# A change to a kernel

A Trainium2 kernel in raw Bass. Each change is traced through the code before it is run; then its result is given, and at the end why.

## The inputs

From the reference program:

~~~python
kernel_name = 'mk_metaformer_d1_conv_nhwc768_r4_23c597'
~~~

The reference program's inputs, by name, type and shape:

~~~text
x: float32 [2, 48, 48, 192]
L0_conv_registers: float32 [16, 192]
L0_conv_qkv_w: float32 [576, 192]
L0_conv_qkv_b: float32 [576]
L0_conv_out_w: float32 [192, 192]
L0_conv_out_b: float32 [192]
L0_ffn_gate_w: float32 [16, 192]
L0_ffn_w1: float32 [16, 512, 192]
L0_ffn_w2: float32 [16, 192, 512]
L0_ffn_w3: float32 [16, 512, 192]
L0_ffn_sw1: float32 [1024, 192]
L0_ffn_sw2: float32 [192, 1024]
L0_ffn_sw3: float32 [1024, 192]
~~~

## The kernel

This version passes the check below. Parts that the changes do not touch are left out, as marked.

~~~python
import itertools
import concourse.bass as bass
from concourse import mybir
from contextlib import ExitStack
def metaformer_block(nc, x, kv_reg_t, wqk, bqk, wv, bv, wo, bo, gate_t, w13a, w13b, w2, sw13, sw2,
                     ident, tri, mask_q, mask_k, token_ids, iota_e, iota_s, list_init, out):
    f32, bf16, i32 = mybir.dt.float32, mybir.dt.bfloat16, mybir.dt.int32
    ALU, ACT, AX = mybir.AluOpType, mybir.ActivationFunctionType, mybir.AxisListType
    ds = bass.ds
    D, SIDE, NB = 192, 48, 12
    BAND = 8 * SIDE
    T = NB * BAND
    NT = T // 128
    QR, QC, HALO = 8, 16, 3
    KR, MC, WC = QR + 2 * HALO, QC + 2 * HALO, 8 + 2 * HALO
    NREG, H, E = 16, 12, 16
    NWIN = KR * WC
    NKEY = NWIN + NREG
    CHUNK = (7 * WC, 7 * WC + NREG)
    NMASK = 330
    PADT = HALO * SIDE
    COL0 = [min(max(8 * j - HALO, 0), SIDE - WC) for j in range(6)]
    MASK0 = [min(max(QC * c - HALO, 0), SIDE - MC) for c in range(3)]
    EDGE = (0, 1, 5)
    EX, INTER = 16, 512
    SINTER = 1024
    SLOTS = 2 * T // 128 + EX
    V8, AHEAD = 8, 7
    USED = (2 * T - EX) // 128 + EX
    RING = 4
    XW = 256
    NBATCH = 3 * NT
    ctx = ExitStack()
    with ctx:
        def sem(name):
            return ctx.enter_context(nc.semaphore(name))
        def sems(name, n):
            return [sem(f"{name}{i}") for i in range(n)]
        v_dram = nc.dram_tensor("v_dram", (T + 2 * PADT, H * 32), f32).ap()
        xn_dram = nc.dram_tensor("xn_dram", (T + 128, XW), f32).ap()
        xt_dram = nc.dram_tensor("xt_dram", (D, T), f32).ap()
        acc_dram = nc.dram_tensor("acc_dram", (T + 128, D), f32).ap()
        list_dram = nc.dram_tensor("list_dram", (128 * SLOTS, 2), i32).ap()
        top = nc.sbuf_usable_end // 64 * 64 - 128
        cursor = [(nc.sbuf_base + 63) // 64 * 64]
        def place(name, shape, dt, at=None):
            size = 2 if dt == bf16 else 4
            for n in shape[1:]:
                size *= n
            size = (size + 31) // 32 * 32
            where = cursor[0] if at is None else at[0]
            t = nc.alloc_sbuf_tensor_at(name, shape, dt, offset=where)
            if at is None:
                cursor[0] += size
            else:
                at[0] += size
            return t
        gate_sb = place("gate_sb", [96, 2, E], f32)
# ... lines 59 to 63 left out
        logits = place("logits", [128, NT, E], f32)
# ... lines 65 to 80 left out
        nmax = place("nmax", [128, 2, 4], f32, at)
# ... lines 82 to 89 left out
        x2 = place("x2", [128, 3, D], f32, at)
        b_st = place("b_st", [128, 6], f32, at)
        b_mv = place("b_mv", [128, 2], f32, at)
        b_ve = place("b_ve", [128, 1], f32, at)
        b_rs = place("b_rs", [128, 1], f32, at)
        minus_half = place("minus_half", [128, 3], f32, at)
        xn2 = place("xn2", [128, 3, XW], f32, at)
        xn2T = place("xn2T", [96, 3, 2, 128], f32, at)
# ... lines 98 to 157 left out
        ps = ctx.enter_context(nc.psum_tensor("ps", [128, 8, 512], f32))
# ... lines 159 to 190 left out
        b_nm = sem("b_nm")
# ... lines 192 to 201 left out
        b_x2 = sem("b_x2")
        b_var = sem("b_var")
        b_pow = sem("b_pow")
        b_xn2 = sem("b_xn2")
        b_xTps = sem("b_xTps")
        b_xT = sem("b_xT")
        b_gps = sem("b_gps")
        b_lg = sem("b_lg")
        b_x2st = sems("b_x2st", 3)
        b_xn2st = sems("b_xn2st", 3)
# ... lines 212 to 252 left out
        CONSTS, ATTN = 19, 33
        def patch(dram, i, c, w):
            return dram[ds(i * BAND, BAND), :].rearrange("(r c) d -> r c d", c=SIDE)[
                :, QC * c:QC * (c + 1), 0:w]
        def turns(eng, n, body, last=None, apart=1):
            for j in range(apart):
                body(j)
            with eng.Fori(apart, n - 1 if last else n) as j:
                body(j)
            if last:
                last(n - 1)
        def head_of(b, r):
            return 2 * r + b if b < 2 else (8, 10, 9, 11)[r]
        def copies_by(batch):
            on_dve = batch + 1 - (batch + 1) // 3
            return on_dve, 2 * (batch + 1) - on_dve
        block = ctx.enter_context(nc.Block())
        @block.sync
        def _(sp):
            def load_band(n):
                if n >= 2:
                    sp.wait_ge(a_norm, n - 1)
                sp.dma_start(a_x[:, n % 2, :, :], x[n * BAND:(n + 1) * BAND, :].rearrange(
                    "(s p) d -> p s d", p=128)).then_inc(a_xld[n % 2], 16)
            load_band(0)
            load_band(1)
            for dst, src in ((ident_sb, ident), (wv_sb, wv), (bv_sb, bv), (reg_t, kv_reg_t)):
                sp.dma_start(dst[:], src).then_inc(s_const, 16)
            wide_w = wqk.rearrange("p c j x -> p c (j x)")
            for g, lo, hi, at0 in ((0, 0, 128, 0), (1, 128, 192, 0), (1, 128, 192, 64),
                                   (2, 192, 320, 0), (3, 320, 384, 0), (3, 320, 384, 64)):
                sp.dma_start(w_qk[:, :, g, at0:at0 + hi - lo], wide_w[:, :, lo:hi]).then_inc(s_const, 16)
            for g, at0, lo, hi, j in ((0, 0, 0, 96, 0), (0, 96, 0, 32, 1), (1, 0, 32, 96, 1), (1, 64, 32, 96, 1),
                                      (2, 0, 0, 96, 2), (2, 96, 0, 32, 3), (3, 0, 32, 96, 3), (3, 64, 32, 96, 3)):
                sp.dma_start(b_qk[at0:at0 + hi - lo, g:g + 1], bqk[lo:hi, j:j + 1], allow_slow_non_contiguous=True).then_inc(s_const, 16)
            sp.dma_start(iotae_sb[:], iota_e).then_inc(s_const, 16)
            for dst, src in ((bo_sb, bo), (gate_sb, gate_t), (tri_sb, tri.bitcast(bf16)), (ids_sb, token_ids),
                             (iotas_sb, iota_s)):
                sp.dma_start(dst[:], src).then_inc(s_attn, 16)
# ... lines 292 to 309 left out
            def store_v(n):
                sp.wait_ge(a_vev, 3 * n + 3)
                sp.dma_start(v_dram[PADT + n * BAND:PADT + (n + 1) * BAND, :].rearrange("(s p) d -> p s d", p=128),
                             a_v[:, n % 2, :, :]).then_inc(a_vst[n % 2], 16)
            def tile_in(m):
                i, c = m // 3, m % 3
                if m < 3:
                    sp.wait_ge(r_vin, 96)
                    sp.wait_ge(s_pad, 64)
                else:
                    sp.wait_ge(b_V, 12 * (m - 3) + 12)
                for n in range(min(i + 2, NB)):
                    sp.wait_ge(a_vst[n % 2], 16 * (n // 2 + 1))
                rows = v_dram[i * BAND:i * BAND + KR * SIDE, :].rearrange("(r c) d -> r c d", c=SIDE)
                for p in range(2):
                    c0 = COL0[2 * c + p]
                    for k in range(2):
                        sp.dma_start(vst[0:7 * WC, c, p, k, :], rows[7 * k:7 * k + 7, c0:c0 + WC, :]
                                     ).then_inc(b_vld[c], 16)
                if m >= 3:
                    sp.wait_ge(b_xb, m - 2)
                sp.dma_start(x_p[:, c, :], patch(x, i, c, D)).then_inc(b_xld[c], 16)
            def tile_out(m):
                i, c = m // 3, m % 3
                sp.wait_ge(b_x2, m + 1)
                sp.dma_start(patch(acc_dram, i, c, D), x2[:, c, :]).then_inc(b_x2st[c], 16)
                sp.wait_ge(b_xn2, 2 * m + 2)
                sp.dma_start(patch(xn_dram, i, c, XW), xn2[:, c, :]).then_inc(b_xn2st[c], 16)
                sp.wait_ge(b_xT, m + 1)
                sp.dma_start(xt_dram.rearrange("(k p) t -> p k t", k=2)[:, :, 128 * m:128 * (m + 1)],
                             xn2T[:, c, :, :]).then_inc(b_xTst[c], 16)
            for n in range(2, NB):
                load_band(n)
# ... lines 343 to 349 left out
                if 4 <= n < 7:
                    tile_in(n - 4)
            store_v(NB - 2)
            store_v(NB - 1)
            sp.wait_ge(b_S, 8)
            sp.dma_start(sw13a_sb[0:96, :, :], sw13[:, 0, :, :]).then_inc(c_w, 16)
            sp.dma_start(sw13a_sb[96:128, :, :], sw13[0:32, 1, :, :]).then_inc(c_w, 16)
            for k in range(2):
                sp.dma_start(sw13b_sb[64 * k:64 * (k + 1), :], sw13[32:96, 1, k, :]).then_inc(c_w, 16)
            sp.dma_start(sw2_sb[:], sw2).then_inc(c_w, 16)
            for m in range(3, NT):
                tile_in(m)
                tile_out(m - 3)
            for m in range(NT - 3, NT):
                tile_out(m)
            sp.wait_ge(b_lg, NT)
            for c in range(3):
                sp.wait_ge(b_x2st[c], 16 * NB)
                sp.wait_ge(b_xn2st[c], 16 * NB)
                sp.wait_ge(b_xTst[c], 16 * NB)
            def load_x(n):
                tokens = ds(n * BAND, BAND)
                sp.dma_start(c_x[:, n % 2, 0, :], xt_dram[0:128, tokens]).then_inc(c_xld[n % 2], 16)
                for k in range(2):
                    sp.dma_start(c_x[64 * k:64 * (k + 1), n % 2, 1, :],
                                 xt_dram[128:192, tokens]).then_inc(c_xld[n % 2], 16)
            NW = 2 * (NB - EX // 2)
            def load_w13(j):
                if j >= RING:
                    sp.wait_ge(d_a, j - RING + 1)
                    sp.wait_ge(d_b, j - RING + 1)
                e = sp.value_load(slot_expert[0:1, j:j + 1], min_val=0, max_val=EX - 1)
                sp.dma_start(w13r[:, j % RING, 0:2, :], w13a[:, ds(e, 1), :, :].squeeze(1)).then_inc(d_up[j % RING], 16)
                sp.dma_start(w13r[:, j % RING, 2, :], w13b[:, ds(e, 1), :].squeeze(1)).then_inc(d_up[j % RING], 16)
            def c_band(n):
# ... lines 385 to 390 left out
                if 2 * n >= NW:
                    at0 = 2 * n - NW
                    sp.dma_start(w2_sb[:, at0:at0 + 2, :, :], w2[:, at0:at0 + 2, :, :]).then_inc(d_down, 16)
                for s in range(3):
                    sp.wait_ge(c_z, 3 * n + s + 1)
# ... lines 396 to 410 left out
        def _(pool):
            nc.gpsimd.memset(minus_half[:], -0.5).then_inc(s_half, 1)
            pool.wait_ge(s_half, 1)
            def root_a(n):
                pool.wait_ge(a_var, n + 1)
                nc.gpsimd.tensor_tensor(a_rs[:, :], a_ve[:, :], minus_half[:, :], ALU.pow).then_inc(a_pow, 1)
            nc.gpsimd.memset(reg_v[:, :], 1.0).then_inc(s_ones, 1)
            nc.gpsimd.memset(a_v[:, :, :, :], 1.0).then_inc(s_ones, 1)
            root_a(0)
            nc.gpsimd.memset(zeros[:], 0.0).then_inc(s_zero, 1)
            pool.wait_ge(s_zero, 1)
            pool.wait_ge(a_pow, 1)
            nc.gpsimd.memset(vst[96:128, :, :, :, :], 0.0).then_inc(s_kpad, 1)
            pool.wait_ge(s_kpad, 1)
            for at0 in (0, PADT + T):
                nc.gpsimd.memset(k_T[:, :, at0:at0 + PADT], 0.0).then_inc(s_kpad, 1)
            root_a(1)
            nc.gpsimd.memset(wo_sb[:, :, :], 0.0).then_inc(s_wo, 1)
            nc.gpsimd.memset(o_n[:, :, :, :], 0.0).then_inc(s_wo, 1)
            for n in range(2, NB):
                root_a(n)
            def stage_tile(m):
                c = m % 3
                pool.wait_ge(b_xld[c], 16 * (m // 3) + 16)
                if m >= 3:
                    pool.wait_ge(b_x2, m - 2)
                nc.gpsimd.tensor_tensor(xb[:, c, :], x_p[:, c, :], bo_sb[:, :], ALU.add).then_inc(b_xb, 1)
            def root(m):
                pool.wait_ge(b_var, m + 1)
                nc.gpsimd.tensor_tensor(b_rs[:, :], b_ve[:, :], minus_half[:, 0:1], ALU.pow).then_inc(b_pow, 1)
            def normalize_o(m):
                pool.wait_ge(b_ors, m + 1)
                pool.wait_ge(b_oT, 2 * m)
                raw = o_raw[:, :, :].rearrange("p (b q) d -> p b q d", b=3)
                rs = o_rs[:, :].rearrange("p (b q) -> p b q", b=3)
                for b in range(3):
                    nc.gpsimd.tensor_tensor(o_n[:, b // 2, :, 16 * (b % 2):16 * (b % 2) + 16], raw[:, b, :, 0:16],
                                            rs[:, b, :].unsqueeze(2).broadcast_to([128, 4, 16]),
                                            ALU.mult).then_inc(b_on, 1)
            pool.wait_ge(s_attn, 16 * ATTN)
            for m in range(NT + 2):
                if m < NT:
                    stage_tile(m)
                if m >= 2:
                    root(m - 2)
                if 1 <= m <= NT:
                    normalize_o(m - 1)
            pool.wait_ge(r_done, 1)
            pool.wait_ge(l_init, 16)
            def scatter(j):
                for u in range(2):
                    n = 2 * j + u
                    pool.wait_ge(l_sc[u], 32 * j)
                    nc.gpsimd.tensor_copy(idx_stage[:, u, :], pair_idx[:, ds(n, 1), :].squeeze(1)).then_inc(l_cp, 1)
                    nc.gpsimd.tensor_copy(pair_stage[:, u, :, :].rearrange("p a b -> p (a b)"),
                                          pair_val[:, ds(n, 1), :, :].rearrange("p n a b -> p (n a b)")
                                          ).then_inc(l_cp, 1)
                    pool.wait_ge(l_cp, 2 * n + 2)
                    pool.sem_inc(passed_pool, 1)
                    for k in range(2):
                        nc.gpsimd.indirect_dma_start(
                            list_dram, bass.IndirectOffsetOnAxis(ap=idx_stage[:, u, k:k + 1], axis=0),
                            pair_stage[:, u, k, :], None).then_inc(l_sc[u], 16)
            turns(pool, NT // 2, scatter)
            for u in range(2):
                pool.wait_ge(l_sc[u], 32 * NT // 2)
            pool.dma_start(lists[:, :, :].rearrange("p s w -> p (s w)"),
                           list_dram.rearrange("(p s) w -> p (s w)", p=128)).then_inc(l_back, 16)
            pool.wait_ge(l_back, 16)
            def gather(j):
                if j >= V8:
                    pool.wait_ge(d_xTps, j - V8 + 1)
                pool.sem_inc(passed_pool, 1)
                nc.gpsimd.indirect_dma_start(xg[:, j % V8, :], None, xn_dram, bass.IndirectOffsetOnAxis(
                    ap=lists[:, j, 0:1], axis=0)).then_inc(d_g[j % V8], 16)
            def add_rows(j):
                pool.wait_ge(d_y, j + 1)
                if j:
                    pool.wait_ge(d_sc, 16 * j)
                pool.sem_inc(passed_pool, 1)
                nc.gpsimd.indirect_dma_start(acc_dram, bass.IndirectOffsetOnAxis(
                    ap=lists[:, j, 0:1], axis=0), ys[:, j % V8, :], None,
                    compute_op=ALU.add).then_inc(d_sc, 16)
            for j in range(AHEAD):
                gather(j)
            pool.wait_ge(c_acc, 48 * NB)
            for j in range(USED):
                add_rows(j)
# ... lines 499 to 501 left out
        def _(act):
            act.wait_ge(s_const, 16 * CONSTS)
            act.wait_ge(s_bq, 1)
            def xnT_out(n):
                act.wait_ge(a_xTps, n + 1)
                nc.scalar.copy(a_xnT[:, n % 2, :, :], ps[0:96, 0:2, 0:BAND]).then_inc(a_xnTev, 1)
            def q_out(n, k, bank):
                return nc.scalar.activation(
                    q_T[:, k, n * BAND:(n + 1) * BAND].rearrange("p (c r x) -> p r c x", c=SIDE // 8, x=8),
                    ps[:, bank, 0:BAND].rearrange("p (r c x) -> p r c x", c=SIDE // 8, x=8), ACT.Identity,
                    bias=q_bias[:, k:k + 1], scale=q_scale[:, k:k + 1])
            xnT_out(0)
            for n in range(NB):
                act.wait_ge(a_gps, 4 * n + 1)
                q_out(n, 0, 2)
                q_out(n, 1, 2).then_inc(a_qev, 1)
                act.wait_ge(a_gps, 4 * n + 3)
                q_out(n, 2, 4).then_inc(a_qev, 1)
                if n + 1 < NB:
                    xnT_out(n + 1)
                act.wait_ge(a_gps, 4 * n + 4)
                nc.scalar.activation(k_T[:, 1, PADT + n * BAND:PADT + (n + 1) * BAND], ps[:, 5, 0:BAND],
                                     ACT.Identity, bias=b_qk[:, 3:4]).then_inc(a_qev, 1)
                if 6 <= n < 10:
                    r = n - 6
                    act.wait_ge(s_attn, 16 * ATTN)
                    nc.scalar.copy(mask_qs[32 * r:32 * r + 24, :].rearrange("p (c r x) -> p r c x", c=2, x=8),
                                   mask_qn[32 * r:32 * r + 24, :].rearrange("p (r c x) -> p r c x", c=2, x=8)
                                   ).then_inc(s_mq, 1)
            def exps(batch):
                for r in range(4):
                    act.wait_ge(b_nm, 2 * batch + r // 2 + 1)
                    if batch >= 2:
                        act.wait_ge(b_T, 2 * batch - 2)
                    nc.scalar.activation(probs[:, batch % 2, r, :], ps[:, r, 0:NKEY], ACT.Exp,
                                         bias=nmax[:, batch % 2, r:r + 1]).then_inc(b_exp, 1)
            def probsT_out(batch, half):
                act.wait_ge(b_T, 2 * batch + half + 1)
                if batch >= 2:
                    act.wait_ge(b_V, 4 * batch - 4)
                nc.scalar.copy(probsT[0:CHUNK[1], batch % 2, half, :], ps[0:CHUNK[1], 4 + half, :]).then_inc(b_TcA, 1)
            def xT_out(m):
                act.wait_ge(b_xTps, m + 1)
                if m >= 3:
                    act.wait_ge(b_xTst[m % 3], 16 * (m // 3))
                nc.scalar.copy(xn2T[:, m % 3, :, :], ps[0:96, 7, 0:256]).then_inc(b_xT, 1)
            for turn in range(NBATCH + 9):
                if turn % 3 == 2 and 0 <= turn // 3 - 2 < NT:
                    xT_out(turn // 3 - 2)
                if turn < NBATCH:
                    exps(turn)
                if 1 <= turn <= NBATCH:
                    if (turn - 1) % 3 == 2:
                        probsT_out(turn - 1, 0)
                    probsT_out(turn - 1, 1)
            act.wait_ge(r_sub, 1)
            nc.scalar.activation(rt[1][:], rt[0][:], ACT.Exp).then_inc(r_exp, 1)
            def silus(n):
                for q in range(8 * n, 8 * n + 8):
                    act.wait_ge(c_a, q + 1)
                    if q >= 2:
                        act.wait_ge(c_h, q - 1)
                    nc.scalar.activation(s_sg[:, q % 2, :], ps[:, 2 * (q % 3), 0:BAND], ACT.Silu).then_inc(c_silu, 1)
            def xT_out(j):
                act.wait_ge(d_xTps, j + 1)
                if j >= 2:
                    act.wait_ge(d_a, j - 1)
                    act.wait_ge(d_b, j - 1)
                nc.scalar.copy(xa[:, j % 2, :], ps[:, 4 + j % 2, 0:XW]).then_inc(d_xTev, 1)
            def d_silus(j):
                act.wait_ge(d_a, j + 1)
                if j >= 2:
                    act.wait_ge(d_h, j - 1)
                nc.scalar.activation(m_sg[:, j % 2, :], ps[:, 2 * (j % 2), :], ACT.Silu).then_inc(d_silu, 1)
            for n in range(NB):
                silus(n)
            xT_out(0)
            for j in range(USED):
                if j + 1 < USED:
                    xT_out(j + 1)
                d_silus(j)
        @block.vector
        def _(dve):
            steps = [0]
            def step(ins):
                ins.then_inc(dve_s, 1)
                steps[0] += 1
                dve.wait_ge(dve_s, steps[0])
# ... lines 590 to 595 left out
            nc.vector.tensor_scalar(q_bias[:, 0:2], q_scale[:, 0:2], b_qk[:, 0:1], None, ALU.mult)
            nc.vector.tensor_scalar(q_bias[:, 2:3], q_scale[:, 2:3], b_qk[:, 1:2], None, ALU.mult).then_inc(s_bq, 1)
            def stats(n):
                dve.wait_ge(a_xld[n % 2], 16 * (n // 2) + 16)
                for s in range(3):
                    ins = nc.vector.bn_stats(a_st[:, s, :], a_x[:, n % 2, s, :])
                step(ins)
                dve.sem_inc(passed_dve, 1)
                for s in range(3):
                    ins = nc.vector.bn_aggr(a_mv[:, s, :], a_st[:, s, :])
                step(ins)
                nc.vector.tensor_scalar(a_ve[:, :], a_mv[:, :, 1], 1e-6, None, ALU.add).then_inc(a_var, 1)
            def normalize(n):
                dve.wait_ge(a_pow, n + 1)
                if n >= 2:
                    dve.wait_ge(a_xTps, n - 1)
                for s in range(3):
                    ins = nc.vector.tensor_scalar(a_xn[:, n % 2, s, :], a_x[:, n % 2, s, :], a_mv[:, s, 0:1],
                                                  a_rs[:, s:s + 1], ALU.subtract, ALU.mult)
                ins.then_inc(a_norm, 1)
            def v_add(n, s):
                w = 3 * n + s
                dve.wait_ge(a_vps, w + 1)
                nc.vector.tensor_tensor(a_v[:, n % 2, s, :].rearrange("p (h x) -> p h x", x=32)[:, :, 0:16],
                                        ps[:, 6 + w % 2, 0:D].rearrange("p (h d) -> p h d", d=16),
                                        bv_sb[:, :].rearrange("p (h d) -> p h d", d=16), ALU.add).then_inc(a_vev, 1)
# ... lines 622 to 625 left out
            for g in range(2):
                nc.vector.tensor_scalar(k_reg[:, g, :], ps[:, 6, NREG * g:NREG * (g + 1)], b_qk[:, 2 + g:3 + g], None,
                                        ALU.add).then_inc(r_k, 1)
            nc.vector.tensor_tensor(reg_v[:, :].rearrange("p (h x) -> p h x", x=32)[:, :, 0:16],
                                    ps[0:NREG, 7, 0:D].rearrange("p (h d) -> p h d", d=16),
                                    bv_sb[0:NREG, :].rearrange("p (h d) -> p h d", d=16), ALU.add).then_inc(r_v, 2)
            for n in range(NB):
# ... lines 633 to 637 left out
                    stats(n + 1)
                    normalize(n + 1)
                dve.wait_ge(a_gps, 4 * n + 2)
                nc.vector.tensor_scalar(k_T[:, 0, PADT + n * BAND:PADT + (n + 1) * BAND], ps[:, 3, 0:BAND],
                                        b_qk[:, 2:3], None, ALU.add).then_inc(a_kev, 1)
                v_add(n, 2)
            dve.wait_ge(a_qev, 3 * NB)
            nc.vector.memset(ps[:, 4:6, :], 0.0).then_inc(s_tz, 1)
            def maxima(batch):
                dve.wait_ge(b_S, 8 * batch + 8)
                if batch >= 2:
                    dve.wait_ge(b_exp, 4 * batch - 4)
                for half in range(2):
                    nc.vector.tensor_reduce(nmax[:, batch % 2, 2 * half:2 * half + 2],
                                            ps[:, 2 * half:2 * half + 2, 0:NKEY], AX.X, ALU.max,
                                            negate=True).then_inc(b_nm, 1)
            def probsT_out(batch):
                dve.wait_ge(b_T, 2 * batch + 1)
                if batch >= 2:
                    dve.wait_ge(b_V, 4 * batch - 4)
                nc.vector.tensor_copy(probsT[0:CHUNK[1], batch % 2, 0, :], ps[0:CHUNK[1], 4, :]).then_inc(b_TcD, 1)
            def o_turn(m):
                dve.wait_ge(b_V, 12 * m + 12)
                if m:
                    dve.wait_ge(b_on, 3 * m)
                nc.vector.transpose(o_raw[:, :, :].rearrange("p h x -> p (h x)"), ps[:, 6, 0:3 * 128]).then_inc(b_oraw, 1)
            def o_sums(m):
                dve.wait_ge(b_oraw, m + 1)
                nc.vector.reciprocal(o_rs[:, :], o_raw[:, :, 16]).then_inc(b_ors, 1)
            def o_back(m):
                dve.wait_ge(b_on, 3 * m + 3)
                dve.wait_ge(b_Pps, m)
                for a in range(2):
                    nc.vector.transpose(oT[:, a, :].rearrange("p (r h x) -> p h r x", h=2, x=8),
                                        o_n[:, a, :, :].rearrange("p q x -> p (q x)").rearrange(
                                            "p (h r x) -> p h r x", h=2, x=8)).then_inc(b_oT, 1)
            def add_x(m):
                c = m % 3
                dve.wait_ge(b_Pps, m + 1)
                dve.wait_ge(b_xb, m + 1)
                if m >= 3:
                    dve.wait_ge(b_x2st[c], 16 * (m // 3))
                nc.vector.tensor_tensor(x2[:, c, :], ps[:, 7, 0:D], xb[:, c, :], ALU.add).then_inc(b_x2, 1)
            def row_stats(m):
                dve.wait_ge(b_x2, m + 1)
                step(nc.vector.bn_stats(b_st[:, :], x2[:, m % 3, :]))
                dve.sem_inc(passed_dve, 1)
                step(nc.vector.bn_aggr(b_mv[:, :], b_st[:, :]))
                nc.vector.tensor_scalar(b_ve[:, :], b_mv[:, 1:2], 1e-5, None, ALU.add).then_inc(b_var, 1)
            def row_norm(m):
                c = m % 3
                dve.wait_ge(b_pow, m + 1)
                if m >= 3:
                    dve.wait_ge(b_xn2st[c], 16 * (m // 3))
                for lo, hi, at0 in ((0, D, 0), (128, D, D)):
                    nc.vector.tensor_scalar(xn2[:, c, at0:at0 + hi - lo], x2[:, c, lo:hi], b_mv[:, 0:1],
                                            b_rs[:, 0:1], ALU.subtract, ALU.mult).then_inc(b_xn2, 1)
            def logits_out(m):
                dve.wait_ge(b_gps, m + 1)
                nc.vector.tensor_copy(logits[:, m, :], ps[:, 7, 0:E]).then_inc(b_lg, 1)
            maxima(0)
            dve.wait_ge(s_wo, 2)
            for turn in range(NBATCH + 9):
                t, k = turn // 3, turn % 3
                if k == 0 and 0 <= t - 2 < NT:
                    add_x(t - 2)
                if k == 1 and 0 <= t - 3 < NT:
                    logits_out(t - 3)
                if k == 1 and 0 <= t - 1 < NT:
                    o_turn(t - 1)
                if 1 <= turn <= NBATCH and (turn - 1) % 3 != 2:
                    probsT_out(turn - 1)
                if k == 1 and 0 <= t - 1 < NT:
                    o_sums(t - 1)
                if k == 2 and 0 <= t - 1 < NT:
                    o_back(t - 1)
                if turn + 1 < NBATCH:
                    maxima(turn + 1)
                if k == 0 and 0 <= t - 2 < NT:
                    row_stats(t - 2)
                if k == 1 and 0 <= t - 2 < NT:
                    row_norm(t - 2)
            def wide(a):
                return a[:, :].unsqueeze(2).broadcast_to([128, NT, E])
            def narrow(a):
                return a.unsqueeze(1).broadcast_to([128, NT, E])
            def by_tile(a):
                return a[:].rearrange("p e n -> p n e")
            def flat(a):
                return a[:].rearrange("p e n -> p (e n)")
            half = E // 2 * NT
            v = nc.vector
            def scores_to_pairs():
                yield v.tensor_reduce(rs1[0][:], logits[:], AX.X, ALU.max)
                v.tensor_tensor(rt[0][:], logits[:], wide(rs1[0]), ALU.subtract).then_inc(r_sub, 1)
                yield v.memset(seg[:], 1.0)
                v.memset(seg[:, :, 0], 0.0)
                dve.wait_ge(r_exp, 1)
                yield v.tensor_reduce(rs1[0][:], rt[1][:], AX.X, ALU.add)
                yield v.reciprocal(rs1[1][:], rs1[0][:])
                yield v.tensor_tensor(rt[0][:], rt[1][:], wide(rs1[1]), ALU.mult)
                for k in range(2):
                    one_hot = rt[3 + k]
                    yield v.tensor_reduce(top_w[:, :, k], rt[0][:], AX.X, ALU.max)
                    yield v.tensor_tensor(rt[1][:], rt[0][:],
                                          top_w[:, :, k:k + 1].broadcast_to([128, NT, E]), ALU.not_equal)
                    yield v.scalar_tensor_tensor(rt[2][:], rt[1][:], float(2 * E), narrow(iotae_sb[:, :]),
                                                 ALU.mult, ALU.add)
                    yield v.tensor_reduce(rs1[2][:], rt[2][:], AX.X, ALU.min)
                    yield v.tensor_tensor(one_hot[:], narrow(iotae_sb[:, :]), wide(rs1[2]), ALU.is_equal)
                    if k == 0:
                        yield v.scalar_tensor_tensor(rt[0][:], one_hot[:], -2.0, rt[0][:], ALU.mult, ALU.add)
                v.tensor_tensor(by_tile(rt_m), rt[3][:], rt[4][:], ALU.add).then_inc(r_m, 1)
            def pairs_to_rows():
# ... lines 752 to 781 left out
                yield v.tensor_reduce(slot_f[:], slot_cmp[:], AX.X, ALU.add)
                v.tensor_scalar(slot_expert[:], slot_f[:], float(EX - 1), None, ALU.min).then_inc(r_done, 1)
            def take(route, n):
                for ins in itertools.islice(route, n):
                    step(ins)
            def band(n, route=(), pace=0):
                for m in range(8):
# ... lines 789 to 791 left out
                    v.tensor_tensor(s_h[:, m, :], s_sg[:, q % 2, :], ps[:, 2 * (q % 3) + 1, 0:BAND],
                                    ALU.mult).then_inc(c_h, 1)
                    take(route, pace)
                take(route, 99)
                for s in range(3):
# ... lines 797 to 799 left out
                    v.tensor_tensor(c_x2[:, s, :], ps[:, 6 + w % 2, 0:D], c_x2[:, s, :], ALU.add).then_inc(c_z, 1)
            dve.wait_ge(b_lg, NT)
            for c in range(3):
                dve.wait_ge(b_x2st[c], 16 * NB)
                dve.wait_ge(b_xn2st[c], 16 * NB)
                dve.wait_ge(b_xTst[c], 16 * NB)
            route = scores_to_pairs()
# ... lines 807 to 812 left out
            def h_out(j):
                dve.wait_ge(d_silu, j + 1)
                dve.wait_ge(d_b, j + 1)
                if j >= 2:
                    dve.wait_ge(d_yps, j - 1)
                nc.vector.tensor_tensor(m_h[:, j % 2, :], m_sg[:, j % 2, :], ps[:, 2 * (j % 2) + 1, :],
                                        ALU.mult).then_inc(d_h, 1)
            def y_out(j):
                dve.wait_ge(d_yps, j + 1)
                if j >= V8:
                    dve.wait_ge(d_sc, 16 * (j - V8 + 1))
                nc.vector.tensor_scalar(ys[:, j % V8, :], ps[:, 6 + j % 2, 0:D], lists[:, j, 1:2].bitcast(f32), None,
                                        ALU.mult).then_inc(d_y, 1)
            for j in range(USED):
                h_out(j)
# ... lines 828 to 831 left out
        def _(pe):
# ... lines 833 to 842 left out
            def transpose_x(n):
                pe.wait_ge(a_norm, n + 1)
                pe.wait_ge(a_xnTev, n)
                for c in range(2):
                    for s in range(3):
                        ins = tr(ps[0:96, c, 128 * s:128 * (s + 1)], a_xn[:, n % 2, s, 96 * c:96 * (c + 1)],
                                 ident_sb[:, :])
                ins.then_inc(a_xTps, 1)
            def v_mm(n, s):
                w = 3 * n + s
                if w >= 2:
                    pe.wait_ge(a_vev, w - 1)
                for c in range(2):
                    ins = mm(ps[:, 6 + w % 2, 0:D], a_xnT[:, n % 2, c, 128 * s:128 * (s + 1)], wv_sb[:, c, :],
                             start=c == 0, stop=c == 1)
                ins.then_inc(a_vps, 1)
            def group_mm(n, g, bank):
                for c in range(2):
                    ins = mm(ps[:, bank, 0:BAND], w_qk[:, c, g, :], a_xnT[:, n % 2, c, :], start=c == 0, stop=c == 1)
                ins.then_inc(a_gps, 1)
# ... lines 863 to 891 left out
            def scores(batch):
                m, b = batch // 3, batch % 3
                i, c = m // 3, m % 3
                edge = {0: 0, 5: 2}.get(i % 6, 1)
                pe.wait_ge(b_exp, 4 * batch)
                def query(r, p):
                    at0 = i * BAND + 128 * c + 64 * p
                    return q_T[32 * r:32 * r + 32, b, at0:at0 + 64]
                def out(r, p, lo, hi):
                    return ps[64 * p:64 * p + 64, r, lo:hi]
                for r in range(4):
                    for p in range(2):
                        c0 = COL0[2 * c + p]
                        keys = k_T[32 * r:32 * r + 32, b // 2, i * BAND:i * BAND + KR * SIDE].rearrange(
                            "p (r c) -> p r c", c=SIDE)[:, :, c0:c0 + WC]
                        mm(out(r, p, 0, NWIN), query(r, p), keys, start=True, stop=False, skip_group_check=True)
                for r in range(4):
                    for p in range(2):
                        mm(out(r, p, NWIN, NKEY), query(r, p), k_reg[32 * r:32 * r + 32, b // 2, :],
                           start=False, stop=False, skip_group_check=True)
                for r in range(4):
                    for p in range(2):
                        c0 = COL0[2 * c + p] - MASK0[c]
                        here = mask_ks[32 * r:32 * r + 24, edge, c, 0:KR * MC].rearrange(
                            "p (r c) -> p r c", c=MC)[:, :, c0:c0 + WC]
                        mm(out(r, p, 0, NWIN), mask_qs[32 * r:32 * r + 24, 64 * p:64 * p + 64], here, start=False, stop=True,
                           skip_group_check=True).then_inc(b_S, 1)
            def probs_T(batch):
                for r in range(4):
                    pe.wait_ge(b_exp, 4 * batch + r + 1)
                    if batch and r % 2 == 0:
                        on_dve, on_act = copies_by(batch - 1)
                        pe.wait_ge(b_TcD, on_dve)
                        pe.wait_ge(b_TcA, on_act)
                    at0 = 0
                    for k in range(2):
                        col = 256 * (r % 2) + 128 * k
                        ins = tr(ps[0:CHUNK[k], 4 + r // 2, col:col + 128], probs[:, batch % 2, r, at0:at0 + CHUNK[k]],
                                 ident_sb[:, :])
                        at0 += CHUNK[k]
                    if r % 2:
                        ins.then_inc(b_T, 1)
            def values(batch):
                m, b = batch // 3, batch % 3
                if b == 0:
                    pe.wait_ge(b_vld[m % 3], 64 * (m // 3) + 64)
                    pe.wait_ge(b_oraw, m)
                on_dve, on_act = copies_by(batch)
                pe.wait_ge(b_TcD, on_dve)
                pe.wait_ge(b_TcA, on_act)
                for p in range(2):
                    for k in range(2):
                        for r in range(4):
                            h = head_of(b, r)
                            col = 256 * (r % 2) + 128 * k + 64 * p
                            ins = mm(ps[32 * r:32 * r + 32, 6, 128 * b + 64 * p:128 * b + 64 * p + 64],
                                     vst[0:CHUNK[k], m % 3, p, k, 32 * h:32 * h + 32],
                                     probsT[0:CHUNK[k], batch % 2, r // 2, col:col + 64], start=k == 0, stop=k == 1)
                            if p == 1 and k == 1:
                                ins.then_inc(b_V, 1)
            def project(m):
                pe.wait_ge(b_oT, 2 * m + 2)
                if m:
                    pe.wait_ge(b_xT, m)
                for a in range(2):
                    ins = mm(ps[:, 7, 0:D], oT[:, a, :], wo_sb[:, a, :],
                             start=a == 0, stop=a == 1)
                ins.then_inc(b_Pps, 1)
            def token_T(m):
                pe.wait_ge(b_xn2, 2 * m + 2)
                pe.wait_ge(b_lg, m)
                for k in range(2):
                    ins = tr(ps[0:96, 7, 128 * k:128 * (k + 1)], xn2[:, m % 3, 96 * k:96 * (k + 1)], ident_sb[:, :])
                ins.then_inc(b_xTps, 1)
            def gate(m):
                pe.wait_ge(b_xT, m + 1)
                pe.wait_ge(b_x2, min(m + 2, NT))
                for k in range(2):
                    ins = mm(ps[:, 7, 0:E], xn2T[:, m % 3, k, :], gate_sb[:, k, :], start=k == 0, stop=k == 1)
                ins.then_inc(b_gps, 1)
            scores(0)
            for turn in range(NBATCH + 9):
                t, k = turn // 3, turn % 3
                if turn + 1 < NBATCH:
                    scores(turn + 1)
                if turn < NBATCH:
                    probs_T(turn)
                if k == 0 and 0 <= t - 3 < NT:
                    gate(t - 3)
                if k == 1 and 0 <= t - 2 < NT:
                    token_T(t - 2)
                if k == 2 and 0 <= t - 1 < NT:
                    project(t - 1)
                if 1 <= turn <= NBATCH:
                    values(turn - 1)
            def count_pairs(k, made):
                for a in range(2):
                    ins = mm(ps[:, 6 + a, 0:E // 2 * NT], tri_sb[:, k, :],
                             rt_m[:, E // 2 * a:E // 2 * (a + 1), :].rearrange("p e n -> p (e n)"),
                             start=True, stop=True)
                ins.then_inc(made, 1)
            def part(n, m, k, half, first=False):
                bank = 2 * ((8 * n + m) % 3) + k
                return mm(ps[:, bank, 0:BAND], sw13a_sb[half, k, 128 * m:128 * (m + 1)], c_x[half, n % 2, 0, :],
                          start=first, stop=not first)
            def tail(n, m, k, half):
                bank = 2 * ((8 * n + m) % 3) + k
                return mm(ps[:, bank, 0:BAND], sw13b_sb[half, 128 * m:128 * (m + 1)], c_x[half, n % 2, 1, :],
                          start=False, stop=False)
            lo, hi = slice(0, 64), slice(64, 128)
            def chunk_two_thirds(n, m):
                q = 8 * n + m
                if q >= 3:
                    pe.wait_ge(c_silu, q - 2)
                    pe.wait_ge(c_h, q - 2)
                part(n, m, 0, lo, first=True)
                part(n, m, 1, hi, first=True)
                tail(n, m, 0, lo).then_inc(c_lo, 1)
                tail(n, m, 1, hi).then_inc(c_hi, 1)
            def chunk_rest(n, m):
                q = 8 * n + m
                pe.wait_ge(c_hi, q + 1)
                part(n, m, 1, lo).then_inc(c_b, 1)
                pe.wait_ge(c_lo, q + 1)
                part(n, m, 0, hi).then_inc(c_a, 1)
            def band(n):
                pe.wait_ge(c_xld[n % 2], 48 * (n // 2) + 48)
# ... lines 1019 to 1026 left out
                for s in range(3):
# ... lines 1028 to 1037 left out
                    ins.then_inc(c_zps, 1)
            pe.wait_ge(b_lg, NT)
            pe.wait_ge(c_w, 80)
            band(0)
# ... lines 1042 to 1048 left out
            def x_T(j):
                pe.wait_ge(d_g[j % V8], 16 * (j // V8) + 16)
                if j >= 2:
                    pe.wait_ge(d_xTev, j - 1)
                for k in range(2):
                    ins = tr(ps[:, 4 + j % 2, 128 * k:128 * (k + 1)], xg[:, j % V8, 128 * k:128 * (k + 1)],
                             ident_sb[:, :])
                ins.then_inc(d_xTps, 1)
# ... lines 1057 to 1074 left out
            def y_mm(j):
                e = pe.value_load(slot_expert[0:1, j:j + 1], min_val=0, max_val=EX - 1)
                pe.wait_ge(d_h, j + 1)
                if j >= 2:
                    pe.wait_ge(d_y, j - 1)
                for k in range(4):
                    ins = mm(ps[:, 6 + j % 2, 0:D], m_h[:, j % 2, 128 * k:128 * (k + 1)],
                             w2_sb[:].rearrange("p e k d -> p (e k d)")[:, ds(e * (4 * D) + k * D, D)],
                             start=k == 0, stop=k == 3)
                ins.then_inc(d_yps, 1)
# ... lines 1085 to 1095 left out
def _lay_out(x, L0_conv_registers, L0_conv_qkv_w, L0_conv_qkv_b, L0_conv_out_w, L0_conv_out_b,
             L0_ffn_gate_w, L0_ffn_w1, L0_ffn_w2, L0_ffn_w3, L0_ffn_sw1, L0_ffn_sw2, L0_ffn_sw3):
    import numpy as np
    def arr(a):
        return np.asarray(a)
    def halves(w):
        return np.ascontiguousarray(w.reshape(2, 96, -1).transpose(1, 0, 2))
    D, H = 192, 12
# ... lines 1104 to 1124 left out
    def bf(a):
        return (np.ascontiguousarray(a, np.float32).view(np.uint32) >> 16).astype(np.uint16)
# ... lines 1127 to 1156 left out
def kernel(**inputs):
# ... lines 1158 to 1162 left out
    for name, a in _lay_out(**inputs).items():
        arrays[f"in_{name}"] = a
        args.append(nc.dram_tensor(f"in_{name}", a.shape, _mybir.dt.from_np(a.dtype), kind="ExternalInput").ap())
    out = nc.dram_tensor("out", (4608, 192), _mybir.dt.float32, kind="ExternalOutput").ap()
# ... lines 1167 to 1170 left out
~~~

## The check

Each version is built for the chip and then run in the instruction-level simulator with its race detector on. The run must end, and the outputs must be finite and agree with the reference within bounds. A version can fail by a data race, a semaphore race, a deadlock, NaN or inf, wrong values, a read of memory that it has not written, or a refusal by the build. The simulator fills memory that was never written with NaN and refuses most reads of bytes that still belong to an earlier tile.

## Change 1, to the kernel above

~~~diff
--- before.py
+++ after.py
@@ -264,7 +264,7 @@
         def head_of(b, r):
             return 2 * r + b if b < 2 else (8, 10, 9, 11)[r]
         def copies_by(batch):
-            on_dve = batch + 1 - (batch + 1) // 3
+            on_dve = batch + 1 - (batch + 3) // 3
             return on_dve, 2 * (batch + 1) - on_dve
         block = ctx.enter_context(nc.Block())
         @block.sync
@@ -359,8 +359,9 @@
             sp.dma_start(sw2_sb[:], sw2).then_inc(c_w, 16)
             for m in range(3, NT):
                 tile_in(m)
-                tile_out(m - 3)
-            for m in range(NT - 3, NT):
+                if m >= 4:
+                    tile_out(m - 4)
+            for m in range(NT - 4, NT):
                 tile_out(m)
             sp.wait_ge(b_lg, NT)
             for c in range(3):
@@ -448,13 +449,25 @@
                                             rs[:, b, :].unsqueeze(2).broadcast_to([128, 4, 16]),
                                             ALU.mult).then_inc(b_on, 1)
             pool.wait_ge(s_attn, 16 * ATTN)
+            def row_norm(m):
+                c = m % 3
+                pool.wait_ge(b_pow, m + 1)
+                if m >= 3:
+                    pool.wait_ge(b_xn2st[c], 16 * (m // 3))
+                    pool.wait_ge(b_xTps, m - 2)
+                for lo, hi, at0 in ((0, D, 0), (128, D, D)):
+                    nc.gpsimd.tensor_scalar(xn2[:, c, at0:at0 + hi - lo], x2[:, c, lo:hi], b_mv[:, 0:1],
+                                            b_rs[:, 0:1], ALU.subtract, ALU.mult).then_inc(b_xn2, 1)
+            stage_tile(0)
             for m in range(NT + 2):
-                if m < NT:
-                    stage_tile(m)
                 if m >= 2:
                     root(m - 2)
                 if 1 <= m <= NT:
                     normalize_o(m - 1)
+                if m >= 2:
+                    row_norm(m - 2)
+                if m + 1 < NT:
+                    stage_tile(m + 1)
             pool.wait_ge(r_done, 1)
             pool.wait_ge(l_init, 16)
             def scatter(j):
@@ -530,7 +543,7 @@
                                    ).then_inc(s_mq, 1)
             def exps(batch):
                 for r in range(4):
-                    act.wait_ge(b_nm, 2 * batch + r // 2 + 1)
+                    act.wait_ge(b_nm, 3 * batch + min(r, 2) + 1)
                     if batch >= 2:
                         act.wait_ge(b_T, 2 * batch - 2)
                     nc.scalar.activation(probs[:, batch % 2, r, :], ps[:, r, 0:NKEY], ACT.Exp,
@@ -545,15 +558,15 @@
                 if m >= 3:
                     act.wait_ge(b_xTst[m % 3], 16 * (m // 3))
                 nc.scalar.copy(xn2T[:, m % 3, :, :], ps[0:96, 7, 0:256]).then_inc(b_xT, 1)
-            for turn in range(NBATCH + 9):
-                if turn % 3 == 2 and 0 <= turn // 3 - 2 < NT:
-                    xT_out(turn // 3 - 2)
+            for turn in range(NBATCH + 11):
                 if turn < NBATCH:
                     exps(turn)
                 if 1 <= turn <= NBATCH:
-                    if (turn - 1) % 3 == 2:
+                    if (turn - 1) % 3 == 0:
                         probsT_out(turn - 1, 0)
                     probsT_out(turn - 1, 1)
+                if turn % 3 == 2 and 0 <= turn // 3 - 3 < NT:
+                    xT_out(turn // 3 - 3)
             act.wait_ge(r_sub, 1)
             nc.scalar.activation(rt[1][:], rt[0][:], ACT.Exp).then_inc(r_exp, 1)
             def silus(n):
@@ -647,9 +660,8 @@
                 dve.wait_ge(b_S, 8 * batch + 8)
                 if batch >= 2:
                     dve.wait_ge(b_exp, 4 * batch - 4)
-                for half in range(2):
-                    nc.vector.tensor_reduce(nmax[:, batch % 2, 2 * half:2 * half + 2],
-                                            ps[:, 2 * half:2 * half + 2, 0:NKEY], AX.X, ALU.max,
+                for lo, hi in ((0, 1), (1, 2), (2, 4)):
+                    nc.vector.tensor_reduce(nmax[:, batch % 2, lo:hi], ps[:, lo:hi, 0:NKEY], AX.X, ALU.max,
                                             negate=True).then_inc(b_nm, 1)
             def probsT_out(batch):
                 dve.wait_ge(b_T, 2 * batch + 1)
@@ -658,6 +670,8 @@
                 nc.vector.tensor_copy(probsT[0:CHUNK[1], batch % 2, 0, :], ps[0:CHUNK[1], 4, :]).then_inc(b_TcD, 1)
             def o_turn(m):
                 dve.wait_ge(b_V, 12 * m + 12)
+                if m >= 3:
+                    dve.wait_ge(b_gps, m - 2)
                 if m:
                     dve.wait_ge(b_on, 3 * m)
                 nc.vector.transpose(o_raw[:, :, :].rearrange("p h x -> p (h x)"), ps[:, 6, 0:3 * 128]).then_inc(b_oraw, 1)
@@ -677,46 +691,40 @@
                 dve.wait_ge(b_xb, m + 1)
                 if m >= 3:
                     dve.wait_ge(b_x2st[c], 16 * (m // 3))
+                    dve.wait_ge(b_xn2, 2 * (m - 2))
                 nc.vector.tensor_tensor(x2[:, c, :], ps[:, 7, 0:D], xb[:, c, :], ALU.add).then_inc(b_x2, 1)
             def row_stats(m):
                 dve.wait_ge(b_x2, m + 1)
+                if m:
+                    dve.wait_ge(b_xn2, 2 * m)
                 step(nc.vector.bn_stats(b_st[:, :], x2[:, m % 3, :]))
                 dve.sem_inc(passed_dve, 1)
                 step(nc.vector.bn_aggr(b_mv[:, :], b_st[:, :]))
                 nc.vector.tensor_scalar(b_ve[:, :], b_mv[:, 1:2], 1e-5, None, ALU.add).then_inc(b_var, 1)
-            def row_norm(m):
-                c = m % 3
-                dve.wait_ge(b_pow, m + 1)
-                if m >= 3:
-                    dve.wait_ge(b_xn2st[c], 16 * (m // 3))
-                for lo, hi, at0 in ((0, D, 0), (128, D, D)):
-                    nc.vector.tensor_scalar(xn2[:, c, at0:at0 + hi - lo], x2[:, c, lo:hi], b_mv[:, 0:1],
-                                            b_rs[:, 0:1], ALU.subtract, ALU.mult).then_inc(b_xn2, 1)
             def logits_out(m):
                 dve.wait_ge(b_gps, m + 1)
-                nc.vector.tensor_copy(logits[:, m, :], ps[:, 7, 0:E]).then_inc(b_lg, 1)
+                nc.vector.tensor_copy(logits[:, m, :], ps[:, 6, BAND:BAND + E]).then_inc(b_lg, 1)
             maxima(0)
             dve.wait_ge(s_wo, 2)
-            for turn in range(NBATCH + 9):
+            for turn in range(NBATCH + 11):
                 t, k = turn // 3, turn % 3
+                if 1 <= turn <= NBATCH and k != 1:
+                    probsT_out(turn - 1)
                 if k == 0 and 0 <= t - 2 < NT:
                     add_x(t - 2)
-                if k == 1 and 0 <= t - 3 < NT:
-                    logits_out(t - 3)
-                if k == 1 and 0 <= t - 1 < NT:
-                    o_turn(t - 1)
-                if 1 <= turn <= NBATCH and (turn - 1) % 3 != 2:
-                    probsT_out(turn - 1)
-                if k == 1 and 0 <= t - 1 < NT:
-                    o_sums(t - 1)
+                if k == 1:
+                    if 0 <= t - 2 < NT:
+                        row_stats(t - 2)
+                    if 0 <= t - 1 < NT:
+                        o_turn(t - 1)
+                    if 0 <= t - 4 < NT:
+                        logits_out(t - 4)
+                    if 0 <= t - 1 < NT:
+                        o_sums(t - 1)
                 if k == 2 and 0 <= t - 1 < NT:
                     o_back(t - 1)
                 if turn + 1 < NBATCH:
                     maxima(turn + 1)
-                if k == 0 and 0 <= t - 2 < NT:
-                    row_stats(t - 2)
-                if k == 1 and 0 <= t - 2 < NT:
-                    row_norm(t - 2)
             def wide(a):
                 return a[:, :].unsqueeze(2).broadcast_to([128, NT, E])
             def narrow(a):
@@ -936,6 +944,8 @@
                 if b == 0:
                     pe.wait_ge(b_vld[m % 3], 64 * (m // 3) + 64)
                     pe.wait_ge(b_oraw, m)
+                    if m >= 4:
+                        pe.wait_ge(b_lg, m - 3)
                 on_dve, on_act = copies_by(batch)
                 pe.wait_ge(b_TcD, on_dve)
                 pe.wait_ge(b_TcA, on_act)
@@ -951,39 +961,39 @@
                                 ins.then_inc(b_V, 1)
             def project(m):
                 pe.wait_ge(b_oT, 2 * m + 2)
-                if m:
-                    pe.wait_ge(b_xT, m)
+                if m >= 2:
+                    pe.wait_ge(b_xT, m - 1)
                 for a in range(2):
                     ins = mm(ps[:, 7, 0:D], oT[:, a, :], wo_sb[:, a, :],
                              start=a == 0, stop=a == 1)
                 ins.then_inc(b_Pps, 1)
             def token_T(m):
                 pe.wait_ge(b_xn2, 2 * m + 2)
-                pe.wait_ge(b_lg, m)
+                pe.wait_ge(b_x2, min(m + 2, NT))
                 for k in range(2):
                     ins = tr(ps[0:96, 7, 128 * k:128 * (k + 1)], xn2[:, m % 3, 96 * k:96 * (k + 1)], ident_sb[:, :])
                 ins.then_inc(b_xTps, 1)
             def gate(m):
                 pe.wait_ge(b_xT, m + 1)
-                pe.wait_ge(b_x2, min(m + 2, NT))
                 for k in range(2):
-                    ins = mm(ps[:, 7, 0:E], xn2T[:, m % 3, k, :], gate_sb[:, k, :], start=k == 0, stop=k == 1)
+                    ins = mm(ps[:, 6, BAND:BAND + E], xn2T[:, m % 3, k, :], gate_sb[:, k, :], start=k == 0, stop=k == 1)
                 ins.then_inc(b_gps, 1)
             scores(0)
-            for turn in range(NBATCH + 9):
+            for turn in range(NBATCH + 11):
                 t, k = turn // 3, turn % 3
                 if turn + 1 < NBATCH:
                     scores(turn + 1)
                 if turn < NBATCH:
                     probs_T(turn)
-                if k == 0 and 0 <= t - 3 < NT:
-                    gate(t - 3)
-                if k == 1 and 0 <= t - 2 < NT:
-                    token_T(t - 2)
+                if 1 <= turn <= NBATCH:
+                    values(turn - 1)
+                if k == 0:
+                    if 0 <= t - 3 < NT:
+                        token_T(t - 3)
+                    if 0 <= t - 4 < NT:
+                        gate(t - 4)
                 if k == 2 and 0 <= t - 1 < NT:
                     project(t - 1)
-                if 1 <= turn <= NBATCH:
-                    values(turn - 1)
             def count_pairs(k, made):
                 for a in range(2):
                     ins = mm(ps[:, 6 + a, 0:E // 2 * NT], tri_sb[:, k, :],
~~~

### Trace

**Step 1. Hunks in order.**
- `copies_by`: the DVE/ACT split of `b_TcD`/`b_TcA` counts.
- SP: `tile_out` lags `tile_in` by 4, with 3 slots of `x2`, `xn2`, `xn2T`.
- Pool: `row_norm` moves here (`xn2`, `b_xn2`), with waits on `b_pow`, `b_xn2st`, `b_xTps`. `stage_tile` runs one tile ahead.
- ACT: `b_nm` is 3 per batch, half 0 is copied for batch%3==0, `xT_out(m)` moves to turn 3(m+3)+2, and there are NBATCH+11 turns.
- DVE: `maxima` is in three parts. `o_turn` waits on `b_gps`; `add_x` and `row_stats` wait on `b_xn2`. `logits_out` reads bank 6, columns 384:400, and the turn is reordered.
- PE: `values` waits on `b_lg`. `project` and `token_T` (bank 7) have new waits. `gate` writes bank 6, columns 384:400, with its `b_x2` wait gone and its turn later.

**Step 2. `copies_by`.** ACT copies half 0 for batches 0, 3, 6. The count up to batch b is b//3+1 = (b+3)//3. For b=0, on_dve=0 and on_act=2. For b=2, on_dve=2 and on_act=4. DVE copies when `k != 1`, which is batch%3 != 0. For b=107, on_dve = 108-36 = 72. The counts agree.

**Step 3. Maxima.** `3 * batch + min(r, 2) + 1` gives 1, 2, 3, 3 for batch 0. Banks 0, 1 and 2:4 are reduced in that order, so ACT reads a bank only after DVE has left it. `scores` waits `b_exp` for 4*batch, which follows all three reductions. Closed.

**Step 4. SP.** m=3 stores nothing, m=4 stores tile 0, m=35 stores 31, then 32..35 follow. Can `add_x(m)` starve on `b_x2st`? It needs `tile_out(m-3)`, issued in SP trip m+1 after `tile_in(m+1)`. That needs `b_V` of tile m-2 and `b_xb` m-1, both earlier than DVE turn 3(m+2). The preceding `tile_out(m-4)` needs `xT_out(m-4)` at ACT turn 3(m-1)+2, also earlier. Closed.

**Step 5. Row norm on Pool.** The operands are SBUF fp32 with [128,1] scalars, and no PSUM is touched. `x2` and `b_mv` are complete before `b_var`, which `root(m)` waits for. `b_rs` is covered by `b_pow, m + 1`, a semaphore wait as the Trainium skill's GPSIMD page asks between Pool instructions where cores differ. Reuse of `b_mv` and `b_ve` is held by `dve.wait_ge(b_xn2, 2 * m)`. Reuse of `b_rs` is held because `root(m+1)` needs `b_var`, which follows that wait. `x2` reuse has `b_xn2, 2 * (m - 2)`, which is `row_norm(m-3)`. `xn2` reuse has its store and `b_xTps, m - 2`, which is `token_T(m-3)`. Columns 0:192 and 192:256 fit XW=256.

**Step 6. Pool deadlock?** Trip 2 runs `root(0)` (DVE turn 7), `normalize_o(1)` (`o_sums(1)`, turn 7, after `row_stats(0)`), `row_norm(0)`, then `stage_tile(3)`, which needs `tile_in(3)` and `b_x2` 1. `row_stats(1)` in turn 10 needs `b_xn2` 2, already given. `stage_tile(m+1)` needs `add_x(m-2)` from turn 3m, before `normalize_o(m)` is wanted. No cycle.

**Step 7. Bank 7.** The PE order is `project(m+1)`, `token_T(m)`, `project(m+2)`. `token_T(m)` waits `b_x2` m+2, so `add_x(m+1)` has read. `project(m+2)` waits `b_xT` m+1, so `xT_out(m)` has read. `xn2T` slot reuse: `gate(m-3)` (turn 3(m+1)) precedes `token_T(m)` (turn 3(m+3)) on PE. The skill's tensor engine page says MATMULs complete in program order, so `b_xTps` covers it.

**Step 8. Bank 6, middle trips.** BAND=384, and 384+16 fits 512. `gate(m)` runs at turn 3(m+4), after `values` of tile m+3 has finished its groups, so its start flag clears no open sum. `o_turn(m+3)` waits `b_gps` m+1, so it follows `gate(m)`. `logits_out(m)` follows on DVE. `values` of tile m+4 waits `b_oraw` m+4 and `b_lg` m+1. For m=1, `gate(1)` at turn 15 lies behind tile 4's `values` at turn 13, which waits `b_lg` 1. The middle is closed.

**Step 9. What orders `gate(m)` after `logits_out(m-1)` once no `values` call remains?** `gate` itself waits only `b_xT, m + 1`. The last tile is 35; its batch 0 waits `b_lg` 32, which covers `gate(32)`.
- `gate(33)`, turn 111: preceded by `token_T(34)`, waiting `b_x2` 36. `add_x(35)` is DVE turn 111, after `logits_out(32)` in turn 109. Ordered.
- `gate(34)`, turn 114: preceded by `token_T(35)`, waiting `b_xn2` 72 and `b_x2` 36. `b_xn2` 72 comes from Pool after `row_stats(35)` in DVE turn 112. In that turn the code runs `row_stats(t - 2)` before `logits_out(t - 4)`, so `row_stats(35)` precedes `logits_out(33)` and proves nothing about its read. `xT_out(34)` depends on `token_T(34)` and the store of tile 31, neither of which involves `logits_out(33)`.
- `gate(35)`, turn 117: waits `b_xT` 36. `xT_out(35)` depends on `token_T(35)`, which PE issues before `gate(34)`, and on the store of tile 32. Nothing reaches `logits_out(34)`, DVE turn 115.

**Step 10. Could another wait close it?** `b_lg` is waited in the PE turn loop only in `values`; the later `pe.wait_ge(b_lg, NT)` comes after the loop. The old `token_T` had `pe.wait_ge(b_lg, m)`, which the change removed. So `logits_out(34)` reads `ps[:, 6, 384:400]` while `gate(35)` may write the same bytes, and likewise 33 against 34. The PSUM page also makes a PE write beside a DVE read in one bank and quadrant a collision.

**Step 11. Remaining turns.** 119 turns reach 118, where `logits_out(35)` runs. `xT_out(35)` is at turn 116 and `gate(35)` at 117. All loops complete, and no hang is seen.

**Step 12. Weighing.** Counts, slots and progress hold. The one fault is the missing order between the last `logits_out` reads and the following `gate` writes in bank 6, absent on every schedule as an ordering edge. Values might still be right by luck of timing, but a race detector should report the pair first. The forecast is a data race.

Verdict before the run: it fails with a data race (chance of passing: 6 in 100).

### Result

The version failed with a data race.

~~~text
PsumBankConflict: PSUM bank conflict (core 0): PE WRITE(ps) and the earlier Activation READ(ps) both use PSUM bank 7, partitions 0-31, and nothing orders them: the earlier instruction is Activation instruction #675 and engine PE is only synchronized with Activation instructions through #674.
Prior Instruction I-6550 : ACT TensorCopy wait:S[b_xTst1]>=176 out=[dt.float32@xn2T_85_set+256:[[768, 96], [1, 256]]] in=[dt.float32@ps_set+3584:[[4096, 96], [1, 256]]]  update:S[b_xT]++1
Current Instruction I-17721 :  PE Matmult wait:S[b_x2]>=36 out=[dt.float32@ps_set+3584:[[4096, 96], [1, 128]]] in=[dt.float32@ident_sb_50_set:[[128, 128], [1, 128]], dt.float32@xn2_84_set+512:[[768, 128], [1, 96]]] start_tensor_calc=True stop_tensor_calc=True is_transpose=True tile_size=(128, 128) tile_position=(0, 0) 
~~~

## Trying a fix

The message names bank 7. The Activation read waits `b_xTst1` for 176 = 16 * 11, so it is `xT_out(34)`. The PE transpose waits `b_x2` for 36 and reads `xn2` at 512, slot 2, so it is `token_T(35)`. For m up to 34, `project(m + 1)` stands before `token_T(m)` and waits `b_xT` for m. No `project(36)` exists; `project(35)` waits only for 34, which covers `xT_out(33)`. The change set this off: `project(m)` now waits `b_xT` only for m-1, `gate(m-1)`, which waits `b_xT` for m, now stands behind `token_T(m)`, and the `b_lg` wait of `token_T`, whose chain through `gate` implied that read too, is gone. `token_T(m)` has to wait `b_xT` for m itself. The same slip at the tail is in `gate`, which loses the `values` wait on `b_lg`: steps 9 and 10 hold, so `gate(m)` has to wait `b_lg` for m.

~~~diff
--- before.py
+++ after.py
@@ -971,4 +971,5 @@
                 pe.wait_ge(b_xn2, 2 * m + 2)
                 pe.wait_ge(b_x2, min(m + 2, NT))
+                pe.wait_ge(b_xT, m)
                 for k in range(2):
                     ins = tr(ps[0:96, 7, 128 * k:128 * (k + 1)], xn2[:, m % 3, 96 * k:96 * (k + 1)], ident_sb[:, :])
@@ -976,4 +977,5 @@
             def gate(m):
                 pe.wait_ge(b_xT, m + 1)
+                pe.wait_ge(b_lg, m)
                 for k in range(2):
                     ins = mm(ps[:, 6, BAND:BAND + E], xn2T[:, m % 3, k, :], gate_sb[:, k, :], start=k == 0, stop=k == 1)
~~~

`b_xT` 35 covers `xT_out(34)`, and `b_lg` 34 and 35 cover the last logits reads. The new risk is a deadlock. `xT_out(m-1)` is in ACT turn 3m+8, before `token_T(m)` in PE turn 3m+9; `logits_out(m-1)` is in DVE turn 3m+10, before `gate(m)` in turn 3m+12, and needs only `gate(m-1)` and older values. Earlier trips already imply both waits. A pass is likely, with some doubt left for code after the loops that the early stop hid. Chance of passing: 90 in 100.

The patched version passed the check.

The run confirms that no order error or deadlock is left under the check; the patched version was not run on a chip. The patch cures the fault and gives up nothing of the change: on middle trips `project(m + 1)` and `values` already carry both orders. The `gate` wait was not tested alone. The forecast's "needs only `gate(m-1)` and older values" is false: `logits_out(m-1)` also stands behind `row_stats(m+1)`, which waits for `add_x(m+1)` and Pool's `row_norm(m)`.

## Why change 1 failed

Two engines on one PSUM bank and quadrant have to be ordered, by the Trainium skill's PSUM page. Before the change the `b_xT` waits of `project(m)` and `gate(m-1)`, both ahead of `token_T(m)`, gave that order for the transpose against the Activation read, and `pe.wait_ge(b_lg, m)` in `token_T` gave it against the logits read and for the `gate(m)` behind it. By that page an overlap on a chip raises an error, and colliding readers mostly get wrong data; the transpose could also overwrite columns before they are copied. Whether the timing lets them meet was not run.

The trace in hindsight. The outcome was reached by another pair than the reported one. Step 7 should have decided it: it relied on "`project(m+2)` waits `b_xT` m+1", a guard whose last instance is `project(35)`, and never ran the last `token_T`.

Step 12 is false in "The one fault is the missing order between the last `logits_out` reads and the following `gate` writes in bank 6": the bank 7 pair is another, and it was reported first. Steps 9 and 10 hold: `gate(34)` and `gate(35)` lack an edge from `logits_out(33)` and `logits_out(34)`. No message showed that second fault; the patched version closes it with `pe.wait_ge(b_lg, m)` in `gate`.

To carry over. When a wait is removed from a pipelined PSUM user and a neighbouring call on the same engine now supplies the order, run the drain turns for each bank shared, and find which neighbour calls no longer exist there.
